# Weight-fold prologue: reassignment of PSUM banks between the small transposes and the product groups, with the tensor-engine order and waits to match

A Trainium2 kernel in raw Bass, reviewed for correctness before it was run.

## The reference

~~~python
import numpy as np
import jax
import jax.numpy as jnp
def _softmax(x, axis=-1):
    return jax.nn.softmax(x, axis=axis)
def _gelu(x):
    return jax.nn.gelu(x, approximate=True)
def _silu(x):
    return jax.nn.silu(x)
def _sigmoid(x):
    return jax.nn.sigmoid(x)
def _layernorm(x, axis=-1, eps=1e-05):
    m = jnp.mean(x, axis=axis, keepdims=True)
    v = jnp.var(x, axis=axis, keepdims=True)
    return (x - m) / jnp.sqrt(v + eps)
def _scatter_add(tgt, idx, src, axis=0):
    return tgt.at[idx].add(src)
def _segment_sum(src, seg, n):
    return jax.ops.segment_sum(src, seg, n)
kernel_name = 'mk_recurrent_d1_jaxref_r4_894da2'
def setup_inputs(seed: int=0):
    np.random.seed(seed)
    _w = jnp.asarray
    def _L0_attn_setup():
        import jax, jax.numpy as jnp
        import numpy as np
        HIDDEN = 512
        KEY = 512
        EPS = 1e-05
        key = jax.random.key(seed)
        k1, k2, k3 = jax.random.split(key, 3)
        B, S = (4, 512)
        x = jax.random.normal(k1, (B, S, HIDDEN), dtype=jnp.float32)
        bq = 1.0 / np.sqrt(HIDDEN)
        qkv = jax.random.uniform(k2, (HIDDEN, KEY * 3), minval=-bq, maxval=bq, dtype=jnp.float32)
        bo = 1.0 / np.sqrt(KEY)
        o_proj = jax.random.uniform(k3, (KEY, HIDDEN), minval=-bo, maxval=bo, dtype=jnp.float32)
        gamma = jnp.ones((HIDDEN,), dtype=jnp.float32)
        beta = jnp.zeros((HIDDEN,), dtype=jnp.float32)
        return {'x': x, 'qkv': qkv, 'o_proj': o_proj, 'gamma': gamma, 'beta': beta}
    _L0_attn_in = _L0_attn_setup()
    def _L0_ffn_setup():
        import jax, jax.numpy as jnp
        import numpy as np
        from jax import lax
        E = 8
        K = 2
        D = 512
        H = 352
        NS = 2
        B, T = (2, 512)
        EPS = 1e-20
        HS = H * NS
        def _silu(v):
            return v * jax.nn.sigmoid(v)
        key = jax.random.key(seed)
        ks = jax.random.split(key, 8)
        s = 0.02
        return {'x': jax.random.normal(ks[0], (B, T, D), jnp.float32), 'router_w': jax.random.normal(ks[1], (E, D), jnp.float32) * 0.006, 'wg': jax.random.normal(ks[2], (E, D, H), jnp.float32) * s, 'wu': jax.random.normal(ks[3], (E, D, H), jnp.float32) * s, 'wd': jax.random.normal(ks[4], (E, H, D), jnp.float32) * s, 'sg': jax.random.normal(ks[5], (D, HS), jnp.float32) * s, 'su': jax.random.normal(ks[6], (D, HS), jnp.float32) * s, 'sd': jax.random.normal(ks[7], (HS, D), jnp.float32) * s}
    _L0_ffn_in = _L0_ffn_setup()
    _d = {'L0_attn_x': _L0_attn_in['x'], 'L0_attn_qkv': _L0_attn_in['qkv'], 'L0_attn_o_proj': _L0_attn_in['o_proj'], 'L0_attn_gamma': _L0_attn_in['gamma'], 'L0_attn_beta': _L0_attn_in['beta'], 'L0_ffn_router_w': _L0_ffn_in['router_w'], 'L0_ffn_wg': _L0_ffn_in['wg'], 'L0_ffn_wu': _L0_ffn_in['wu'], 'L0_ffn_wd': _L0_ffn_in['wd'], 'L0_ffn_sg': _L0_ffn_in['sg'], 'L0_ffn_su': _L0_ffn_in['su'], 'L0_ffn_sd': _L0_ffn_in['sd']}
    _x0 = _d['L0_attn_x']
    _d['L0_attn_x'] = jax.random.normal(jax.random.fold_in(jax.random.key(seed), 1), (4, 1024, 512), dtype=_x0.dtype)
    del _x0
    return _d
def reference(L0_attn_x, L0_attn_qkv, L0_attn_o_proj, L0_attn_gamma, L0_attn_beta, L0_ffn_router_w, L0_ffn_wg, L0_ffn_wu, L0_ffn_wd, L0_ffn_sg, L0_ffn_su, L0_ffn_sd):
    def _L0_attn_ref(x, qkv, o_proj, gamma, beta):
        import jax, jax.numpy as jnp
        import numpy as np
        HIDDEN = 512
        KEY = 512
        EPS = 1e-05
        residual = x
        mu = jnp.mean(x, axis=-1, keepdims=True)
        var = jnp.mean((x - mu) ** 2, axis=-1, keepdims=True)
        x_norm = (x - mu) / jnp.sqrt(var + EPS) * gamma + beta
        q = x_norm @ qkv[:, :KEY]
        k = x_norm @ qkv[:, KEY:2 * KEY]
        v = x_norm @ qkv[:, 2 * KEY:]
        scale = 1.0 / jnp.sqrt(jnp.float32(KEY))
        scores = jnp.einsum('bsk,btk->bst', q, k) * scale
        S_len = x.shape[1]
        causal = jnp.tril(jnp.ones((S_len, S_len), dtype=bool))
        scores = jnp.where(causal[None], scores, -jnp.inf)
        attn = jax.nn.softmax(scores, axis=-1)
        out = attn @ v
        out = out @ o_proj
        return out + residual
    def _L0_ffn_ref(x, router_w, wg, wu, wd, sg, su, sd):
        import jax, jax.numpy as jnp
        import numpy as np
        from jax import lax
        E = 8
        K = 2
        D = 512
        H = 352
        NS = 2
        B, T = (2, 512)
        EPS = 1e-20
        HS = H * NS
        def _silu(v):
            return v * jax.nn.sigmoid(v)
        b, t, d = x.shape
        xf = x.reshape(b * t, d)
        n = xf.shape[0]
        gates = jax.nn.softmax(xf @ router_w.T, axis=-1)
        topv, topi = lax.top_k(gates, K)
        masked = jnp.zeros_like(gates).at[jnp.arange(n)[:, None], topi].set(topv)
        masked = masked / (masked.sum(axis=-1, keepdims=True) + EPS)
        def step(acc, p):
            wg_e, wu_e, wd_e, g_e = p
            y = _silu(xf @ wg_e) * (xf @ wu_e) @ wd_e
            return (acc + y * g_e[:, None], None)
        routed, _ = lax.scan(step, jnp.zeros_like(xf), (wg, wu, wd, masked.T))
        shared = _silu(xf @ sg) * (xf @ su) @ sd
        return (routed + shared).reshape(b, t, d)
    x = L0_attn_x
    xn = _layernorm(x, axis=-1)
    s = _L0_attn_ref(xn, L0_attn_qkv, L0_attn_o_proj, L0_attn_gamma, L0_attn_beta)
    g = _silu(_L0_ffn_ref(xn, L0_ffn_router_w, L0_ffn_wg, L0_ffn_wu, L0_ffn_wd, L0_ffn_sg, L0_ffn_su, L0_ffn_sd))
    x = x + s * g
    return x
_drawn_inputs = setup_inputs
def setup_inputs(seed=0):
    import zlib
    import numpy as np
    out = dict(_drawn_inputs(seed))
    spreads = {'L0_attn_gamma': (1.0, 0.6), 'L0_attn_beta': (0.0, 0.8)}
    factors = {'L0_attn_qkv': 8.0,
     'L0_attn_o_proj': 8.0,
     'L0_ffn_router_w': 4.543,
     'L0_ffn_wg': 3.986,
     'L0_ffn_wu': 3.902,
     'L0_ffn_wd': 3.905}
    for name, (base, spread) in spreads.items():
        noise = np.random.default_rng([zlib.crc32(name.encode()), seed]).standard_normal(out[name].shape)
        drawn = base * np.exp(spread * noise) if base else spread * noise
        out[name] = jnp.asarray(drawn.astype(out[name].dtype))
    for name, factor in factors.items():
        out[name] = (out[name] * factor).astype(out[name].dtype)
    return out
~~~

## The kernel before

This version failed with a data race:

~~~text
PsumBankConflict: PSUM bank conflict (core 0): PE WRITE(bank5) and the earlier Activation READ(bank5) both use PSUM bank 5, partitions 0-31, and nothing orders them: the earlier instruction is Activation instruction #9 and engine PE is only synchronized with Activation instructions through #8. Two engines may not access one 2048-byte PSUM bank within the same 32-partition quadrant at the same time, reads included and whether or not their bytes overlap (here partitions 0-127 on Activation and 0-127 on PE): the bank is one single-ported RAM per partition and the hardware does not arbitrate. On trn2 the NEFF runs to completion and NRT reports TRAINIUM_NC_ERROR_TYPE_PSUM_COLLISION (NRT_EXEC_COMPLETED_WITH_ERR, code 1004), a colliding read can return corrupted data and a colliding Activation or DVE write is mostly dropped; measured for every pairing of a PE write, an Activation read or write and a DVE read or write in one block, clean across quadrants and across banks. Order the two with a semaphore wait, or put them on different banks. (neuron-cc's scheduler fences such pairs, in a pass concourse does not run; Tile serializes the accesses to each PSUM bank.)
Prior Instruction I-6081 : ACT Activation wait:S[fold_group_done]>=6 out=[dt.float16@arena_set+21504:[[104112, 128], [1, 512]]] in=[dt.float32@bank5_set:[[512, 128], [1, 512]], 0, 64, 0] func=ActivationFunctionType.Copy  update:S[fold_hi_done]++1
[cut]
~~~

Parts that the change does not touch are left out, as marked.

~~~python
from contextlib import ExitStack
import concourse.bass as bass
from concourse import mybir
F32, F16 = mybir.dt.float32, mybir.dt.float16
I32, U32 = mybir.dt.int32, mybir.dt.uint32
ALU = mybir.AluOpType
ACT = mybir.ActivationFunctionType
AX = mybir.AxisListType.X
P = 128
S_XN = 64.0
S_W = 256.0
S_H = 16.0
S_QKVO = 64.0
S_FOLD = 16.0
S_Q = 4.0
LN_P = 6.931471805599453
EPS_LN = 1e-5
EPS_GATE = 1e-20
def mixture_attention_kernel(nc, x, qkv, o_proj, gamma, beta, router_w, wg, wu, wd, sg, su, sd, out):
    B, S, D = x.shape
    E, _, H = wg.shape
    N = B * S
    KC = D // P
    NT = N // P
    HC = -(-H // P)
    HP = HC * P
    HR = H - (HC - 1) * P
    NS = sg.shape[1] // H
    SLOT_TILES = 2 * NT + E - 1
    X_FLAT = x.rearrange("b s d -> (b s) d")
    OUT_FLAT = out.rearrange("b s d -> (b s) d")
    ROW = 2 * D + 16
    xn_rows = nc.dram_tensor("xn_rows", [N, ROW], F16, kind="Internal").ap()
    bias_row = nc.dram_tensor("bias_row", [D], F32, kind="Internal").ap()
    shared_rows = nc.dram_tensor("shared_rows", [N, D], F32, kind="Internal").ap()
    slot_rows = nc.dram_tensor("slot_rows", [SLOT_TILES * P, D], F32, kind="Internal").ap()
    folded = nc.dram_tensor("folded", [P, 2 * KC * 2 * D], F16, kind="Internal").ap()
    with ExitStack() as ctx:
        def sb(name, shape, dt):
            return ctx.enter_context(nc.sbuf_tensor(name, shape, dt))
        def sem(name):
            return ctx.enter_context(nc.semaphore(name))
# ... lines 43 to 50 left out
        wide = [ctx.enter_context(nc.psum_tensor(f"pair{i}", [P, 1024], F32)) for i in range(2)]
        banks = [wide[i // 2][:, (i % 2) * 512:(i % 2 + 1) * 512] for i in range(4)]
        banks += [ctx.enter_context(nc.psum_tensor(f"bank{i}", [P, 512], F32)) for i in range(4, 8)]
        mean = sb("mean", [P, NT], F32)
# ... lines 55 to 124 left out
        UNIT_SCALE = 1.0 / (S_XN * S_W)
        H_SCALE = S_H / (S_XN * S_W)
        Y_SCALE = 1.0 / (S_H * S_W)
        Q_SCALE = S_Q / (S_FOLD * S_XN)
        def router_part(part):
            return shared_in[:, 0, :, part, H:H + E]
        DEFERRED = (5, 9, 13, 17, 21, 25)
        USUAL = [n for n in range(NT) if n not in DEFERRED]
        LATE = len(USUAL)
        x_loaded = [sem(f"x_loaded{u}") for u in range(2)]
        fold_stored = sem("fold_stored")
        bias_stored = sem("bias_stored")
        stats_step = sem("stats_step")
        var_ready = sem("var_ready")
        seed_ready = sem("seed_ready")
        root_step = sem("root_step")
        rstd_kept = sem("rstd_kept")
        xn_ready = sem("xn_ready")
        x16_hi = sem("x16_hi")
        x16_lo = sem("x16_lo")
        x_turned = [sem(f"x_turned{u}") for u in range(3)]
        xn_stored = [sem(f"xn_stored{u}") for u in range(2)]
        norm_consts = sem("norm_consts")
        unit_ready = sem("unit_ready")
        unit_step = sem("unit_step")
        x16_unit = sem("x16_unit")
        raw_at = 88 * 1024
        raw_gate, raw_end = carve(raw_at, [KC, NS * H], F32)
        raw_up, raw_end = carve(raw_end, [KC, NS * H], F32)
        raw_down, raw_end = carve(raw_end, [NS, HC, D], F32)
        shared_in_loaded = [sem(f"shared_in_loaded{n}") for n in range(2 * NS)]
        shared_down_loaded = [sem(f"shared_down_loaded{b}") for b in range(NS)]
        shared_hi = sem("shared_w_hi")
        shared_lo = sem("shared_w_lo")
        splits = []
        for b in range(NS):
            for m, raw in enumerate((raw_gate, raw_up)):
                splits.append((shared_in_loaded[2 * b + m], 16, raw[:, :, b * H:(b + 1) * H],
                               lambda part, b=b, m=m: shared_in[:, b, :, part, m * (H + E):m * (H + E) + H]))
        for b in range(NS):
            splits.append((shared_down_loaded[b], 32, raw_down[:, b, 0:HC - 1, :],
                           lambda part, b=b: shared_down[:, b, 0:HC - 1, part, :]))
            splits.append((shared_down_loaded[b], 32, raw_down[0:HR, b, HC - 1, :],
                           lambda part, b=b: shared_down[0:HR, b, HC - 1, part, :]))
        IN_SPLITS = 2 * NS
        def split_hi(act, n):
            loaded, count, src, target = splits[n]
            act.wait_ge(loaded, count)
            nc.scalar.activation(target(0), src, ACT.Copy, scale=S_W).then_inc(shared_hi, 1)
        def split_lo(dve, n):
            loaded, count, src, target = splits[n]
            dve.wait_ge(shared_hi, n + 1)
            nc.vector.scalar_tensor_tensor(target(1), src, S_W, target(0), ALU.mult, ALU.subtract
                                           ).then_inc(shared_lo, 1)
        NORM_CONSTS = 9
        def seed(pool, t, u):
            pool.wait_ge(var_ready, t + 1)
            pool.tensor_tensor(root_seed[:, u, :], variances[:, u, :], minus_half[:, :],
                               ALU.pow).then_inc(seed_ready, 1)
        def stats(dve, t):
            u = t % 2
            dve.wait_ge(x_loaded[u], (t // 2 + 1) * 16)
            nc.vector.bn_stats(moments[:, u, :], xb[u]).then_inc(stats_step, 1)
            wait_apart(dve, stats_step, 3 * t + 1, norm_consts, NORM_CONSTS)
            nc.vector.bn_aggr(mean_var[:, u, :], moments[:, u, :]).then_inc(stats_step, 1)
            dve.wait_ge(stats_step, 3 * t + 2)
            nc.vector.scalar_tensor_tensor(variances[:, u, :], var_slope[:, :], mean_var[:, u, 1:2], var_floor[:, :],
                                           ALU.mult, ALU.add).then_inc(var_ready, 1)
            nc.vector.tensor_copy(mean[:, t:t + 1], mean_var[:, u, 0:1]).then_inc(stats_step, 1)
        def normalise(dve, t):
            u = t % 2
            v, s = nc.vector, root_seed[:, u, :]
            dve.wait_ge(seed_ready, t + 1)
            v.tensor_tensor(root[:, 0, :], s, s, ALU.mult).then_inc(root_step, 1)
            dve.wait_ge(root_step, 3 * t + 1)
            v.tensor_tensor(root[:, 1, :], root[:, 0, :], variances[:, u, :], ALU.mult).then_inc(root_step, 1)
            dve.wait_ge(root_step, 3 * t + 2)
            v.tensor_scalar(root[:, 0, :], root[:, 1, :], -0.5, 1.5, ALU.mult, ALU.add).then_inc(root_step, 1)
            dve.wait_ge(root_step, 3 * t + 3)
            v.tensor_tensor(kept[:, t, :], root[:, 0, :], s, ALU.mult).then_inc(rstd_kept, 1)
            dve.wait_ge(rstd_kept, t + 1)
            v.tensor_scalar(xb[u], xb[u], mean_var[:, u, 0:1], kept[:, t, 1:2], ALU.subtract, ALU.mult
                            ).then_inc(xn_ready, 1)
        def keep_x_high(u):
            nc.scalar.copy(x16[u][:, 0:D], xb[u]).then_inc(x16_hi, 1)
        def x_low(pool, t):
            u = t % 2
            pool.wait_ge(rstd_kept, t + 1)
            pool.tensor_tensor(factor[:, 0:1], kept[:, t, 1:2], variances[:, u, 1:2], ALU.mult).then_inc(unit_step, 1)
            pool.wait_ge(unit_step, 2 * t + 1)
            pool.tensor_tensor(factor[:, 1:2], factor[:, 0:1], kept[:, t, 0:1], ALU.mult).then_inc(unit_step, 1)
            pool.wait_ge(unit_step, 2 * t + 2)
            pool.tensor_scalar(unit[:, t, :], unit_scales[:, :], factor[:, 1:2], None, ALU.mult).then_inc(unit_ready, 1)
            pool.wait_ge(unit_ready, t + 1)
            pool.wait_ge(x16_hi, t + 1)
            pool.tensor_copy(x16[u][:, 2 * D:2 * D + 4].bitcast(F32), unit[:, t, :]).then_inc(x16_unit, 1)
            pool.wait_ge(x16_unit, t + 1)
            pool.tensor_tensor(x16[u][:, D:2 * D], xb[u], x16[u][:, 0:D], ALU.subtract).then_inc(x16_lo, 1)
            pool.wait_ge(x16_lo, t + 1)
        def turn_x16(sp, t):
            sp.wait_ge(x16_lo, t + 1)
            sp.dma_start_transpose(xt[t % 3].rearrange("p s c t -> p (s c) t"),
                                   x16[t % 2][:, 0:2 * D]).then_inc(x_turned[t % 3], 16)
        def store_x16(sp, t):
            u = t % 2
            sp.wait_ge(x16_lo, t + 1)
            sp.dma_start(xn_rows[t * P:(t + 1) * P, :].bitcast(U32), x16[u].bitcast(U32)).then_inc(xn_stored[u], 16)
        PARTS = ((0, 0), (0, 1), (1, 0))
        def fold_programs():
            w_qkv, at = carve(0, [KC, 3 * D], F32)
            w_o, at = carve(at, [KC, D], F32)
            turned, at = carve(at, [2, KC, 2, D], F16)
            v_split, at = carve(at, [KC, 2, D], F16)
            v_turned, at = carve(at, [2, KC, D], F16)
            o_split, at = carve(at, [KC, 2, D], F16)
            fold, at = carve(at, [2, KC, 2, D], F16)
            assert at <= raw_at
            rw, at = carve(raw_end, [D], F32)
            ident, at = carve(at, [P], F32)
            affine_rows, at = carve(at, [P], F32)
            gamma_fold, at = carve(at, [KC], F32)
            beta_rows, at = carve(at, [D], F32)
            weighed, at = carve(at, [D], F32)
            beta_hi, at = carve(at, [KC, 2], F16)
            ab_sum, at = carve(at, [KC], F32)
            ab, at = carve(at, [2, KC], F32)
            ab_hi, at = carve(at, [2, KC, 2], F16)
            uw, at = carve(at, [2, KC], F32)
            assert at <= routed_end
            SMALL = 4
            small = banks[SMALL]
            rw_in = small[:, 0:KC * E].rearrange("p (c e) -> p c e", c=KC)
            affine_in = small[:, KC * E:KC * E + 2 * KC].rearrange("p (a c) -> p a c", a=2)
            ab_at = KC * E + 2 * KC
            ab_in = small[:, ab_at:ab_at + 2 * KC].rearrange("p (n s) -> p n s", s=2)
            uw_at = ab_at + 2 * KC
            S_AB = 16.0
            zeroed = sem("fold_zeroed")
            ident_ready = sem("ident_ready")
            q_loaded = [sem(f"q_loaded{n}") for n in range(KC)]
            k_loaded = [sem(f"k_loaded{i}") for i in range(2)]
            v_loaded = [sem(f"v_loaded{i}") for i in range(2)]
            rest_loaded = sem("o_beta_loaded")
            small_loaded = sem("small_loaded")
            small_turned = sem("small_turned")
            v_moved = [sem(f"v_moved{i}") for i in range(2)]
            affine_kept = sem("affine_kept")
            group_done = sem("fold_group_done")
            hi_done = sem("fold_hi_done")
            lo_done = sem("fold_lo_done")
            small_step = sem("fold_small_step")
            ab_done = sem("ab_done")
            uw_done = sem("uw_done")
            bias_made = sem("bias_made")
            turns = [("turn", m, n) for m in range(2) for n in range(KC)]
            products = [("product", m, n) for m in range(2) for n in range(KC)]
            on_pe = turns + products
            groups = (turns + [("split_v", 2, k) for k in range(KC)] + products[:1]
                      + [("split_o", 0, k) for k in range(KC)] + products[1:])
            bank_of = list(range(2 * KC)) + [5, 6, 7, 0, 1, 2, 3, 5]
            def made(kind, m, n):
                return groups.index((kind, m, n)) + 1
            def group_target(g):
                kind, m, n = groups[g]
                if kind == "turn":
                    return turned[:, m, n], S_QKVO
                if kind == "split_v":
                    return v_split[:, n], S_QKVO
                if kind == "split_o":
                    return o_split[:, n], S_QKVO
                return fold[:, m, n], gamma_fold[:, n:n + 1]
            def group_source(g):
                kind, m, n = groups[g]
                if kind == "split_v":
                    return w_qkv[:, n, 2 * D:3 * D]
                if kind == "split_o":
                    return w_o[:, n, :]
                return banks[bank_of[on_pe.index(groups[g])]][:, :]
            def sync(sp):
                q_rows = qkv.rearrange("(c p) n -> p c n", p=P)
                for n in range(KC):
                    cols = slice(n * P, (n + 1) * P)
                    sp.dma_start(w_qkv[:, :, cols], q_rows[:, :, cols]).then_inc(q_loaded[n], 16)
                for i in range(2):
                    cols = slice(D + i * D // 2, D + (i + 1) * D // 2)
                    sp.dma_start(w_qkv[:, :, cols], q_rows[:, :, cols]).then_inc(k_loaded[i], 16)
                sp.dma_start(xb[0], X_FLAT[0:P, :]).then_inc(x_loaded[0], 16)
                for i in range(2):
                    rows = slice(i * KC // 2, (i + 1) * KC // 2)
                    sp.dma_start(w_qkv[:, rows, 2 * D:3 * D], q_rows[:, rows, 2 * D:3 * D]).then_inc(v_loaded[i], 16)
                sp.dma_start(beta_rows, beta.partition_broadcast(P)).then_inc(rest_loaded, 16)
                sp.dma_start(w_o, o_proj.rearrange("(c p) n -> p c n", p=P)).then_inc(rest_loaded, 16)
                sp.dma_start(xb[1], X_FLAT[P:2 * P, :]).then_inc(x_loaded[1], 16)
                def load_in(n):
                    b, m = n // 2, n % 2
                    raw, w = ((raw_gate, sg), (raw_up, su))[m]
                    sp.dma_start(raw[:, :, b * H:(b + 1) * H],
                                 w.rearrange("(c p) n -> p c n", p=P)[:, :, b * H:(b + 1) * H]
                                 ).then_inc(shared_in_loaded[n], 16)
                load_in(0)
                for k in range(KC):
                    sp.wait_ge(lo_done, made("split_v", 2, k))
                    sp.dma_start_transpose(v_turned[:, :, :, k * P:(k + 1) * P].rearrange("p s c t -> p (s c) t"),
                                           v_split[:, k].rearrange("p s n -> p (s n)")).then_inc(v_moved[k // 2], 16)
                for n in range(1, 2 * NS):
                    load_in(n)
                for b in range(NS):
                    rows, whole = sd[b * H:(b + 1) * H, :], (HC - 1) * P
                    sp.dma_start(raw_down[:, b, 0:HC - 1, :], rows[0:whole, :].rearrange("(c p) n -> p c n", p=P)
                                 ).then_inc(shared_down_loaded[b], 16)
                    sp.dma_start(raw_down[0:HR, b, HC - 1, :], rows[whole:H, :]).then_inc(shared_down_loaded[b], 16)
                for t in range(2):
                    turn_x16(sp, t)
                for t in range(2):
                    store_x16(sp, t)
            def sync_stores(sp):
                for m in range(2):
                    sp.wait_ge(lo_done, made("product", m, KC - 1))
                    sp.dma_start(folded[:, m * KC * 2 * D:(m + 1) * KC * 2 * D],
                                 fold[:, m].rearrange("p c s d -> p (c s d)")).then_inc(fold_stored, 16)
                sp.wait_ge(bias_made, 2)
                sp.dma_start(bias_row.rearrange("(c p) -> p c", p=P), bias_v[:, :],
                             allow_slow_non_contiguous=True).then_inc(bias_stored, 16)
            def gpsimd(pool):
                pool.memset(ident, 0.0).then_inc(zeroed, 1)
                pool.wait_ge(zeroed, 1)
                pool.affine_select(out=ident, in_=ident, compare_op=ALU.not_equal, fill=1.0, base=0,
                                   pattern=[[-1, P]], channel_multiplier=1).then_inc(ident_ready, 1)
                if HR < P:
                    pool.wait_ge(ident_ready, 1)
                    pool.memset(shared_down[HR:P, :, HC - 1], 0.0).then_inc(zeroed, 1)
                    pool.wait_ge(zeroed, 2)
                set_ = [0]
                for to, value in ((minus_half[:, :], -0.5),
                                  (var_slope[:, 0:1], 1.0), (var_slope[:, 1:2], (1.0 + EPS_LN) / (S_XN * S_XN)),
                                  (var_floor[:, 0:1], EPS_LN), (var_floor[:, 1:2], EPS_LN * EPS_LN / (S_XN * S_XN)),
                                  (unit_scales[:, 0:1], UNIT_SCALE * S_XN), (unit_scales[:, 1:2], H_SCALE * S_XN),
                                  (x16[0][:, 2 * D:ROW], 0.0), (x16[1][:, 2 * D:ROW], 0.0)):
                    pool.memset(to, value).then_inc(norm_consts, 1)
                    set_[0] += 1
                    pool.wait_ge(norm_consts, set_[0])
                assert set_[0] == NORM_CONSTS
                for t in range(2):
                    seed(pool, t, t)
                    x_low(pool, t)
            def tensor(pe):
                def turn(m, n):
                    pe.wait_ge(q_loaded[n] if m == 0 else k_loaded[n // 2], 16)
                    for k in range(KC):
                        last = pe.transpose(banks[m * KC + n][:, k * P:(k + 1) * P],
                                            w_qkv[:, k, m * D + n * P:m * D + (n + 1) * P], ident)
                    last.then_inc(group_done, 1)
                def turn_small():
                    pe.wait_ge(small_loaded, 48)
                    pe.wait_ge(lo_done, made("turn", 1, 0))
                    for c in range(KC):
                        pe.transpose(small[:, c * E:(c + 1) * E], rw[0:E, c * P:(c + 1) * P], ident[0:E, 0:E])
                    pe.transpose(small[:, KC * E:KC * E + 2 * KC], affine_rows[0:2 * KC, :],
                                 ident[0:2 * KC, 0:2 * KC]).then_inc(small_turned, 1)
                def product(m, n):
                    bank = banks[bank_of[on_pe.index(("product", m, n))]]
                    q = m * KC + n
                    if m == 1:
                        pe.wait_ge(v_moved[n // 2], 32)
                    if KC - 1 <= q < 2 * KC - 1:
                        pe.wait_ge(ab_done, q - KC + 2)
                    if q == 2 * KC - 1:
                        pe.wait_ge(lo_done, made("product", 0, 0))
                    for c in range(KC):
                        if n == 0:
                            pe.wait_ge(lo_done, made("turn", 1, c) if m == 0 else made("split_o", 0, c))
                        for i, (a, b) in enumerate(PARTS):
                            left, right = ((turned[:, 0, c, a], turned[:, 1, c, b]) if m == 0 else
                                           (v_turned[:, a, c], o_split[:, c, b]))
                            last = pe.matmul(bank[:, :], left[:, n * P:(n + 1) * P], right,
                                             start=(c == 0 and i == 0), stop=(c == KC - 1 and i == 2))
                    last.then_inc(group_done, 1)
                def beta_products():
                    pe.wait_ge(small_step, 3)
                    pe.wait_ge(lo_done, made("split_v", 2, KC - 1))
                    for n in range(KC):
                        at, cols = ab_at + 2 * n, slice(n * P, (n + 1) * P)
                        for k in range(KC):
                            pe.matmul(small[:, at:at + 2], v_split[:, k, 0, cols], beta_hi[:, k, :],
                                      start=(k == 0), stop=False)
                            last = pe.matmul(small[:, at:at + 1], v_split[:, k, 1, cols], beta_hi[:, k, 0:1],
                                             start=False, stop=(k == KC - 1))
                    last.then_inc(ab_done, 1)
                def bias_folds():
                    pe.wait_ge(small_step, 7)
                    for side, weights in enumerate((turned[:, 1], o_split)):
                        for n in range(KC):
                            at = uw_at + (side * KC + n) * 2
                            cols = slice(n * P, (n + 1) * P)
                            for c in range(KC):
                                pe.matmul(small[:, at:at + 2], weights[:, c, 0, cols], ab_hi[:, side, c, :],
                                          start=(c == 0), stop=False)
                                last = pe.matmul(small[:, at:at + 1], weights[:, c, 1, cols], ab_hi[:, side, c, 0:1],
                                                 start=False, stop=(c == KC - 1))
                    last.then_inc(uw_done, 1)
                pe.wait_ge(ident_ready, 1)
                for m in range(2):
                    for n in range(KC):
                        turn(m, n)
                turn_small()
                for n in range(KC):
                    product(0, n)
                for n in range(KC):
                    if n == KC - 1:
                        bias_folds()
                    product(1, n)
                    if n == 0:
                        beta_products()
            def banks_free(pe, b):
                pe.wait_ge(lo_done, made("product", 1, 0) if b == 0 else made("product", 1, 2))
            def scalar(act):
                act.dma_start(rw[0:E, :], router_w).then_inc(small_loaded, 16)
                act.dma_start(affine_rows[0:KC, :], gamma.rearrange("(c p) -> c p", p=P)).then_inc(small_loaded, 16)
                act.dma_start(affine_rows[KC:2 * KC, :], beta.rearrange("(c p) -> c p", p=P)).then_inc(small_loaded, 16)
                def high(kind, m, n):
                    g = groups.index((kind, m, n))
                    if kind == "split_v":
                        act.wait_ge(v_loaded[n // 2], 16)
                    elif kind == "split_o":
                        act.wait_ge(rest_loaded, 32)
                    else:
                        act.wait_ge(group_done, on_pe.index(groups[g]) + 1)
                    to, scale = group_target(g)
                    if (kind, m, n) == ("product", 0, 0):
                        act.wait_ge(affine_kept, 4)
                    nc.scalar.activation(to[:, 0, :], group_source(g), ACT.Copy, scale=scale).then_inc(hi_done, 1)
                def keep_small():
                    act.wait_ge(small_turned, 1)
                    nc.scalar.activation(router_part(0), rw_in, ACT.Copy, scale=S_W).then_inc(affine_kept, 1)
                    nc.scalar.activation(affine[:, :, :], affine_in, ACT.Copy).then_inc(affine_kept, 1)
                    nc.scalar.activation(gamma_fold, affine_in[:, 0, :], ACT.Copy, scale=S_FOLD / (S_QKVO * S_QKVO)
                                         ).then_inc(affine_kept, 1)
                    nc.scalar.activation(gamma_q[:, :], affine_in[:, 0, :], ACT.Copy, scale=Q_SCALE
                                         ).then_inc(affine_kept, 1)
                for m in range(2):
                    for n in range(KC):
                        high("turn", m, n)
                for k in range(KC):
                    high("split_v", 2, k)
                keep_small()
                high("product", 0, 0)
                for k in range(KC):
                    high("split_o", 0, k)
                act.wait_ge(xn_ready, 1)
                keep_x_high(0)
                for n in range(1, KC):
                    high("product", 0, n)
                high("product", 1, 0)
                split_hi(act, 0)
                split_hi(act, 1)
                act.wait_ge(xn_ready, 2)
                keep_x_high(1)
                high("product", 1, 1)
                high("product", 1, 2)
                split_hi(act, 2)
                high("product", 1, 3)
                split_hi(act, 3)
            def vector(dve):
                v = nc.vector
                def low(kind, m, n):
                    g = groups.index((kind, m, n))
                    dve.wait_ge(hi_done, g + 1)
                    to, scale = group_target(g)
                    v.scalar_tensor_tensor(to[:, 1, :], group_source(g), scale, to[:, 0, :],
                                           ALU.mult, ALU.subtract).then_inc(lo_done, 1)
                def beta_row(n):
                    dve.wait_ge(rest_loaded, 32)
                    v.tensor_tensor_reduce(weighed, banks[n][:, :], beta_rows, S_AB, 0.0, ALU.mult, ALU.add,
                                           accum_out=ab[:, 0, n:n + 1]).then_inc(ab_done, 1)
                def split_small():
                    dve.wait_ge(affine_kept, 4)
                    v.scalar_tensor_tensor(router_part(1), rw_in, S_W, router_part(0), ALU.mult, ALU.subtract
                                           ).then_inc(small_step, 1)
                    v.tensor_scalar(beta_hi[:, :, 0], affine[:, 1, :], S_AB, None, ALU.mult).then_inc(small_step, 1)
                    dve.wait_ge(small_step, 2)
                    v.scalar_tensor_tensor(beta_hi[:, :, 1], affine[:, 1, :], S_AB, beta_hi[:, :, 0],
                                           ALU.mult, ALU.subtract).then_inc(small_step, 1)
                def split_ab():
                    dve.wait_ge(ab_done, KC + 1)
                    v.tensor_reduce(ab_sum, ab_in, AX, ALU.add).then_inc(small_step, 1)
                    dve.wait_ge(small_step, 4)
                    v.tensor_scalar(ab[:, 1, :], ab_sum, 1.0 / S_QKVO, None, ALU.mult).then_inc(small_step, 1)
                    dve.wait_ge(small_step, 5)
                    v.tensor_copy(ab_hi[:, :, :, 0], ab).then_inc(small_step, 1)
                    dve.wait_ge(small_step, 6)
                    v.tensor_tensor(ab_hi[:, :, :, 1], ab, ab_hi[:, :, :, 0], ALU.subtract).then_inc(small_step, 1)
                def keep_bias():
                    dve.wait_ge(uw_done, 1)
                    v.tensor_reduce(uw.rearrange("p a c -> p (a c)"),
                                    small[:, uw_at:uw_at + 4 * KC].rearrange("p (n s) -> p n s", s=2),
                                    AX, ALU.add).then_inc(small_step, 1)
                    dve.wait_ge(small_step, 8)
                    v.scalar_tensor_tensor(bias_q[:, :], uw[:, 0, :], S_Q / (S_AB * S_QKVO),
                                           affine[:, 0, :], ALU.mult, ALU.mult).then_inc(bias_made, 1)
                    v.tensor_scalar(bias_v[:, :], uw[:, 1, :], S_Q / (S_AB * S_QKVO), None, ALU.mult
                                    ).then_inc(bias_made, 1)
                for m in range(2):
                    for n in range(KC):
                        low("turn", m, n)
                stats(dve, 0)
                for k in range(KC):
                    low("split_v", 2, k)
                split_small()
                beta_row(0)
                beta_row(1)
                normalise(dve, 0)
                low("product", 0, 0)
                for k in range(KC):
                    low("split_o", 0, k)
                beta_row(2)
                low("product", 0, 1)
                beta_row(3)
                low("product", 0, 2)
                stats(dve, 1)
                low("product", 0, 3)
                low("product", 1, 0)
                split_ab()
                split_lo(dve, 0)
                normalise(dve, 1)
                split_lo(dve, 1)
                low("product", 1, 1)
                low("product", 1, 2)
                split_lo(dve, 2)
                low("product", 1, 3)
# ... lines 554 to 576 left out
        HALF = 512
        TH, NH = HALF // P, S // HALF
        QT = S // P
# ... lines 580 to 611 left out
        def expert_stages(fold):
            fold_sync, fold_stores, fold_gpsimd, fold_tensor, fold_banks_free, fold_scalar, fold_vector = fold
            assert NT == KC * E and KC == 4 and HC == 3 and NS == 2
            g_banks, u_banks = (banks[0], banks[2]), (banks[1], banks[3])
            y_bank, logit_bank = (banks[4], banks[6]), (banks[5], banks[7])
            rank_bank, count_bank, token_bank = banks[5], banks[7], banks[5]
            late_logits_done = sem("late_logits_done")
            late_logits_kept = sem("late_logits_kept")
# ... lines 620 to 644 left out
            SPLIT_STEPS = LATE - 2
            assert SPLIT_STEPS >= E * HC
            FULL = [s for s in range(SPLIT_STEPS) if len(normal_in(s)) < 2]
# ... lines 648 to 660 left out
            W = SLOT_TILES
            RING = 3
            PARTS_HOT = 4
            TG = NT // PARTS_HOT
            def tables_at(at, end, *kinds):
                made = []
                for shape, dt in kinds:
                    v, at = carve(at, shape, dt)
                    made.append(v)
                assert at <= end
                return made, at
            xb_size, in_size = D * 4, 2 * H * 4
            by_token, per_tile = ([NT, E], F32), ([NT], F32)
# ... lines 674 to 699 left out
            CONSTS = 8
# ... lines 701 to 789 left out
            ROUTING = LATE - 2
# ... lines 791 to 821 left out
            T = SLOT_TILES
# ... lines 823 to 828 left out
            y_bufs, index = (y_out, y_late), (index0, index1)
            slot_y_bank = banks[4], banks[6]
            index_ready = sem("index_ready")
            slot_unit_kept = sem("slot_unit_kept")
# ... lines 833 to 850 left out
            with nc.Block() as block:
                @block.sync
                def _(sp):
# ... lines 854 to 882 left out
                    def store_y(t):
                        n = t if t < 0 else (USUAL + list(DEFERRED))[t]
                        sp.wait_ge(y_ready, t + 1)
                        sp.dma_start(shared_rows[n * P:(n + 1) * P, :], y_out).then_inc(y_stored, 16)
# ... lines 887 to 1138 left out
                def _(act):
# ... lines 1140 to 1145 left out
                    def silu(n, b):
                        act.wait_ge(gu_done, n + 1)
                        wait(act, h_lo, n - 1)
                        t = (USUAL + list(DEFERRED))[n // 2]
                        nc.scalar.activation(sbuf[b], g_banks[b][:, 0:H], ACT.Silu,
                                             scale=unit[:, t, 0:1]).then_inc(silu_done, 1)
# ... lines 1152 to 1233 left out
                def _(dve):
                    v = nc.vector
                    def hidden(n, b):
                        dve.wait_ge(silu_done, n + 1)
                        t = (USUAL + list(DEFERRED))[n // 2]
                        v.scalar_tensor_tensor(sbuf[b], u_banks[b][:, 0:H], unit[:, t, 1:2], sbuf[b],
                                               ALU.mult, ALU.mult).then_inc(h_ready, 1)
# ... lines 1241 to 1306 left out
        def stage4():
            ORDER = list(range(1, QT, 2)) + list(range(QT - 2, -1, -2))
            QG = NH * KC
            PG = QG + QT
            BEGIN_GROUP, END_GROUP = {3: 0, 6: 1, 9: 2, 11: 3, 13: 4}, {5: 0, 8: 1, 11: 2, 13: 3}
            BEGIN_STEP, END_STEP = {1: 5, 3: 6, 5: 7}, {0: 4, 3: 5, 5: 6, 7: 7}
# ... lines 1313 to 1316 left out
            X_AHEAD = 4
# ... lines 1318 to 1329 left out
            assert at <= early_at
            pv_banks = banks[4], banks[5]
            proj_banks = banks[6], banks[7], banks[0], banks[1], banks[2], banks[3]
            SOFT = 1.0 / (S_Q * S_XN * float(D) ** 0.5)
            causal_zeroed = sem("causal_zeroed")
# ... lines 1335 to 1687 left out
_INS = ['L0_attn_x', 'L0_attn_qkv', 'L0_attn_o_proj', 'L0_attn_gamma', 'L0_attn_beta', 'L0_ffn_router_w',
        'L0_ffn_wg', 'L0_ffn_wu', 'L0_ffn_wd', 'L0_ffn_sg', 'L0_ffn_su', 'L0_ffn_sd']
_OUTS = [((4, 1024, 512), 'float32')]
def kernel(**inputs):
# ... lines 1692 to 1697 left out
    for name in _INS:
        a = _np.ascontiguousarray(inputs[name])
        arrays[f"in_{name}_dram"] = a
        args.append(nc.dram_tensor(f"in_{name}_dram", a.shape, _mybir.dt.from_np(a.dtype), kind="ExternalInput").ap())
    for i, (shape, dtype) in enumerate(_OUTS):
        dt = _mybir.dt.from_np(_np.dtype(dtype))
        args.append(nc.dram_tensor(f"out_{i}_dram", shape, dt, kind="ExternalOutput").ap())
# ... lines 1705 to 1709 left out
~~~

## The change

The fold prologue transposes the q and k weights into all eight PSUM banks, then multiplies the split weights into banks that the vector engine has already drained. The change gives the first and last products bank 4, whose transpose is drained by the time the first product may start. The small router/affine/bias workspace moves to bank 5. The small transposes now run after the first product and wait for the second k transpose to be drained, which should remove the reported bank conflict without delaying the first product.

~~~diff
--- before.py
+++ after.py
@@ -250,10 +250,9 @@
             ab, at = carve(at, [2, KC], F32)
             ab_hi, at = carve(at, [2, KC, 2], F16)
             uw, at = carve(at, [2, KC], F32)
             assert at <= routed_end
-            SMALL = 4
-            small = banks[SMALL]
+            small = banks[5]
             rw_in = small[:, 0:KC * E].rearrange("p (c e) -> p c e", c=KC)
             affine_in = small[:, KC * E:KC * E + 2 * KC].rearrange("p (a c) -> p a c", a=2)
             ab_at = KC * E + 2 * KC
             ab_in = small[:, ab_at:ab_at + 2 * KC].rearrange("p (n s) -> p n s", s=2)
@@ -280,9 +279,9 @@
             products = [("product", m, n) for m in range(2) for n in range(KC)]
             on_pe = turns + products
             groups = (turns + [("split_v", 2, k) for k in range(KC)] + products[:1]
                       + [("split_o", 0, k) for k in range(KC)] + products[1:])
-            bank_of = list(range(2 * KC)) + [5, 6, 7, 0, 1, 2, 3, 5]
+            bank_of = list(range(2 * KC)) + [4, 6, 7, 0, 1, 2, 3, 4]
             def made(kind, m, n):
                 return groups.index((kind, m, n)) + 1
             def group_target(g):
                 kind, m, n = groups[g]
@@ -375,9 +374,9 @@
                                             w_qkv[:, k, m * D + n * P:m * D + (n + 1) * P], ident)
                     last.then_inc(group_done, 1)
                 def turn_small():
                     pe.wait_ge(small_loaded, 48)
-                    pe.wait_ge(lo_done, made("turn", 1, 0))
+                    pe.wait_ge(lo_done, made("turn", 1, 1))
                     for c in range(KC):
                         pe.transpose(small[:, c * E:(c + 1) * E], rw[0:E, c * P:(c + 1) * P], ident[0:E, 0:E])
                     pe.transpose(small[:, KC * E:KC * E + 2 * KC], affine_rows[0:2 * KC, :],
                                  ident[0:2 * KC, 0:2 * KC]).then_inc(small_turned, 1)
@@ -425,11 +424,12 @@
                 pe.wait_ge(ident_ready, 1)
                 for m in range(2):
                     for n in range(KC):
                         turn(m, n)
-                turn_small()
                 for n in range(KC):
                     product(0, n)
+                    if n == 0:
+                        turn_small()
                 for n in range(KC):
                     if n == KC - 1:
                         bias_folds()
                     product(1, n)
~~~

## The check

The check is the build for the chip, then a run in the instruction-level simulator with its race detector on. The run must end, and the outputs must be finite and agree with the reference within bounds. The ways it can end:

A. it passes
B. a data race: two accesses to the same memory (SBUF, PSUM or DRAM) that nothing orders, a PSUM bank conflict among them
C. a semaphore race: a wait that different increments can meet, or an increment or clear that is not ordered with a wait and can change what the wait sees
D. deadlock or hang: instructions wait on each other for ever, whether the build finds the cycle, the simulator stops, or the run times out
E. NaN or inf turns up in an output or on the way
F. wrong values: finite, but they differ from the reference by more than the check allows
G. a read of memory that was never written or still holds another tile's data, or an access out of bounds
H. the build refuses the kernel: no space, an operand or instruction that the hardware rules do not allow, or a check of the builder such as low-precision accumulation
I. the chip stops the program with an error

## The review, before the run

`lo_done` counts by group: turns 1–8, split_v 9–12, product(0,0) 13, split_o 14–17, product(0,1..3) 18–20, product(1,0..3) 21–24.

**The reported conflict.** product(0,0) now writes bank 4, last used by turn(1,0). Its first matmul follows `lo_done >= 5`. The DVE low of that group waits `hi_done` first, so both the ACT and DVE reads of bank 4 are ordered. This conflict is closed.

**Small bank 5.** `turn_small` waits `made("turn", 1, 1)` = 6. product(0,0) has already waited for 8 at c=3, so the bank is free.
- ACT reads it after `small_turned`, and DVE after `affine_kept >= 4`.
- `beta_products` waits `small_step >= 3`, and `bias_folds` waits `small_step >= 7`. Both follow the earlier reads.
- Each `start` clears written bits only over finished groups. Safe.

**Other product banks.**
- Banks 6 and 7 were drained at `lo_done >= 8`.
- product(1,3) reuses bank 4 after `made("product", 0, 0)` = 13. Safe.

**Deadlock.** product(0,0) needs only the turns. ACT `keep_small` waits for `turn_small`, which waits for nothing later on ACT. The `group_done` order is unchanged, because `turn_small` does not increment it. No cycle found.

**Banks 0–3, least trusted.** `beta_row(n)` reads `banks[n]` on DVE and increments `ab_done`. Products 3..6 overwrite banks 0..3 after `pe.wait_ge(ab_done, q - KC + 2)`, which asks for 1, 2, 3, 4.

`beta_products` also ends with `last.then_inc(ab_done, 1)`, on PE. It runs directly after product(1,0), before product(1,1) and product(1,2) wait.
- product(1,1) waits `ab_done >= 3` to protect bank 2 from `beta_row(2)`. The count of 3 can be beta_row 0, 1, 2, or beta_row 0, 1 plus PE's own increment.
- product(1,2) waits for 4 to protect bank 3. The count of 4 can be beta_row 0, 1, 2 plus PE.

Another wait might still order these. At product(1,0) PE has `lo_done >= 17`, the last split_o. On DVE `beta_row(2)` comes after that low, so it is not covered. `beta_products` waits only `small_step >= 3` and `lo_done >= 12`, both earlier. `v_moved` is older still. PE's increment and `beta_row(2)` are therefore concurrent, and the wait does not identify which increment met it.

Timing is probably benign. One 512-wide DVE pass should finish before PE completes three wide and 32 narrow matmuls. Nothing enforces that. A detector reasoning from order would report an ambiguous wait on `ab_done`, or a bank 2 conflict between PE and DVE. `split_ab` waits for all `KC + 1` increments and is unambiguous.

**Hand-over to the next stage.** `logit_bank` starts at bank 5 and `y_bank` at bank 4.
- `fold_banks_free` covers only banks 0–3 and whatever was drained by 21 or 23.
- The last reader of bank 5 is now `keep_bias` on DVE, called in code not shown, after low product(1,3). If it follows the last shared split, the first logit write to bank 5 may be unordered with it. The PSUM page of the Trainium skill says two engines may not touch one bank and quadrant together, even at disjoint columns.
- Bank 4 looks safer, since y matmuls should follow a DVE hidden step.

**Numerics and shapes.** Scales, splits and slices are unchanged. The small columns end at `uw_at + 16` = 64, inside one bank. No new unwritten reads were found.

The changed lines are sound for the conflict they target. The run now reaches the shared `ab_done` count, which the earlier failure hid.

Chances: A 35%, B 23%, C 35%, D 2%, E 1%, F 2%, G 1%, H 1%, I 0%.

Forecast: C

## The result

The version failed with a data race.

~~~text
RaceCondition: Single-core race (core 0)
WRITE(arena) without proper synchronization with prior op WRITE(arena) which is DVE instruction #20, but this WRITE is only synchronized with DVE instructions through #18.
Prior Instruction I-6993 : DVE TENSOR_TENSOR_REDUCE wait:S[o_beta_loaded]>=32 out=[dt.float32@arena_set+32516:[[52056, 128], [1, 512]], dt.float32@arena_set+33036:[[52056, 128], [1, 1]]] in=[dt.float32@pair0_set:[[1024, 128], [1, 512]], dt.float32@arena_set+32004:[[52056, 128], [1, 512]], 0, 16] isa_opcode=174 verify=True op_name=TENSOR_TENSOR_REDUCE rd1_en=True subdim=0 shape=CustomDveShape.TTSS imm2=0.0 row=1 perf_max=0 stateful=False 
Current Instruction I-6995 : DVE TENSOR_TENSOR_REDUCE wait:S[o_beta_loaded]>=32 out=[dt.float32@arena_set+32516:[[52056, 128], [1, 512]], dt.float32@arena_set+33037:[[52056, 128], [1, 1]]] in=[dt.float32@pair0_set+512:[[1024, 128], [1, 512]], dt.float32@arena_set+32004:[[52056, 128], [1, 512]], 0, 16] isa_opcode=174 verify=True op_name=TENSOR_TENSOR_REDUCE rd1_en=True subdim=0 shape=CustomDveShape.TTSS imm2=0.0 row=1 perf_max=0 stateful=False 
~~~

## The repair

A later version passed the same check. Against the failing version:

~~~diff
--- before.py
+++ after.py
@@ -402,19 +402,19 @@
                     pe.wait_ge(small_step, 3)
                     pe.wait_ge(lo_done, made("split_v", 2, KC - 1))
                     for n in range(KC):
                         at, cols = ab_at + 2 * n, slice(n * P, (n + 1) * P)
                         for k in range(KC):
                             pe.matmul(small[:, at:at + 2], v_split[:, k, 0, cols], beta_hi[:, k, :],
                                       start=(k == 0), stop=False)
                             last = pe.matmul(small[:, at:at + 1], v_split[:, k, 1, cols], beta_hi[:, k, 0:1],
                                              start=False, stop=(k == KC - 1))
-                    last.then_inc(ab_done, 1)
+                    last.then_inc(uw_done, 1)
                 def bias_folds():
                     pe.wait_ge(small_step, 7)
                     for side, weights in enumerate((turned[:, 1], o_split)):
                         for n in range(KC):
                             at = uw_at + (side * KC + n) * 2
                             cols = slice(n * P, (n + 1) * P)
                             for c in range(KC):
                                 pe.matmul(small[:, at:at + 2], weights[:, c, 0, cols], ab_hi[:, side, c, :],
                                           start=(c == 0), stop=False)
@@ -488,57 +488,59 @@
                 v = nc.vector
                 def low(kind, m, n):
                     g = groups.index((kind, m, n))
                     dve.wait_ge(hi_done, g + 1)
                     to, scale = group_target(g)
                     v.scalar_tensor_tensor(to[:, 1, :], group_source(g), scale, to[:, 0, :],
                                            ALU.mult, ALU.subtract).then_inc(lo_done, 1)
                 def beta_row(n):
                     dve.wait_ge(rest_loaded, 32)
+                    wait(dve, ab_done, n)
                     v.tensor_tensor_reduce(weighed, banks[n][:, :], beta_rows, S_AB, 0.0, ALU.mult, ALU.add,
                                            accum_out=ab[:, 0, n:n + 1]).then_inc(ab_done, 1)
                 def split_small():
                     dve.wait_ge(affine_kept, 4)
                     v.scalar_tensor_tensor(router_part(1), rw_in, S_W, router_part(0), ALU.mult, ALU.subtract
                                            ).then_inc(small_step, 1)
                     v.tensor_scalar(beta_hi[:, :, 0], affine[:, 1, :], S_AB, None, ALU.mult).then_inc(small_step, 1)
                     dve.wait_ge(small_step, 2)
                     v.scalar_tensor_tensor(beta_hi[:, :, 1], affine[:, 1, :], S_AB, beta_hi[:, :, 0],
                                            ALU.mult, ALU.subtract).then_inc(small_step, 1)
                 def split_ab():
-                    dve.wait_ge(ab_done, KC + 1)
+                    dve.wait_ge(ab_done, KC)
+                    dve.wait_ge(uw_done, 1)
                     v.tensor_reduce(ab_sum, ab_in, AX, ALU.add).then_inc(small_step, 1)
                     dve.wait_ge(small_step, 4)
                     v.tensor_scalar(ab[:, 1, :], ab_sum, 1.0 / S_QKVO, None, ALU.mult).then_inc(small_step, 1)
                     dve.wait_ge(small_step, 5)
                     v.tensor_copy(ab_hi[:, :, :, 0], ab).then_inc(small_step, 1)
                     dve.wait_ge(small_step, 6)
                     v.tensor_tensor(ab_hi[:, :, :, 1], ab, ab_hi[:, :, :, 0], ALU.subtract).then_inc(small_step, 1)
                 def keep_bias():
-                    dve.wait_ge(uw_done, 1)
+                    dve.wait_ge(uw_done, 2)
                     v.tensor_reduce(uw.rearrange("p a c -> p (a c)"),
                                     small[:, uw_at:uw_at + 4 * KC].rearrange("p (n s) -> p n s", s=2),
                                     AX, ALU.add).then_inc(small_step, 1)
                     dve.wait_ge(small_step, 8)
                     v.scalar_tensor_tensor(bias_q[:, :], uw[:, 0, :], S_Q / (S_AB * S_QKVO),
                                            affine[:, 0, :], ALU.mult, ALU.mult).then_inc(bias_made, 1)
                     v.tensor_scalar(bias_v[:, :], uw[:, 1, :], S_Q / (S_AB * S_QKVO), None, ALU.mult
                                     ).then_inc(bias_made, 1)
                 for m in range(2):
                     for n in range(KC):
                         low("turn", m, n)
                 stats(dve, 0)
                 for k in range(KC):
                     low("split_v", 2, k)
                 split_small()
                 beta_row(0)
+                normalise(dve, 0)
                 beta_row(1)
-                normalise(dve, 0)
                 low("product", 0, 0)
                 for k in range(KC):
                     low("split_o", 0, k)
                 beta_row(2)
                 low("product", 0, 1)
                 beta_row(3)
                 low("product", 0, 2)
                 stats(dve, 1)
                 low("product", 0, 3)
~~~

## Which parts matter

Each of these was run through the same check:

- the repair without its part at lines 517 to 517 (from `dve.wait_ge(uw_done, 1)`) of the failing version: passed the check
- the repair without its part at lines 534 to 535 (from `beta_row(1)`) of the failing version: passed the check
- only the part of the repair at lines 497 to 497 (from `v.tensor_tensor_reduce(weighed, banks[n][:, :], beta_rows, S_AB, 0.0, `) of the failing version: failed with a semaphore race ("SemaphoreRace: PE (I-2062) increments semaphore 159:ab_done from 4 to 5 and is not ordered after DVE (I-7024)'s wait for it >= 3, which can be met by DVE (I-13107) (incremented it to 3) and also by this update: on hardware the wait may pass after either.")
- the repair without its part at lines 411 to 411 (from `last.then_inc(ab_done, 1)`) of the failing version: failed with a semaphore race ("SemaphoreRace: PE (I-2062) increments semaphore 159:ab_done from 4 to 5 and is not ordered after DVE (I-7024)'s wait for it >= 3, which can be met by DVE (I-13108) (incremented it to 3) and also by this update: on hardware the wait may pass after either.")
- the repair without its part at lines 508 to 508 (from `dve.wait_ge(ab_done, KC + 1)`) of the failing version: deadlocked ("DeadlockException: Deadlock detected! / simulate(): machine quiescent with 67 timeline(s) still parked — deadlock: /   core 0 I-13101: parked on DeviceAcquire { device: Engine { engine: Activation, component: WAIT_STAGE }, role: OTHER, parts: DeviceParts { mask: 65535, mode: 0 } }")
- only the part of the repair at lines 411 to 411 (from `last.then_inc(ab_done, 1)`) of the failing version: failed with a data race, as before

## Why

The fault is in `beta_row`, which the change did not touch. All four calls give `v.tensor_tensor_reduce` the same elementwise output, `weighed`, carved once as `[D]`. Of the two outputs, only the second, `ab[:, 0, n:n + 1]`, differs between calls. The only wait is `dve.wait_ge(rest_loaded, 32)`, which concerns DMA and says nothing about an earlier `beta_row`.

The message names this pair. Both instructions write `arena_set+32516` for 512 elements. Their second outputs are adjacent words (33036 and 33037), and their PSUM inputs are `pair0_set` and `pair0_set+512`, which are banks 0 and 1. They are therefore `beta_row(0)` and `beta_row(1)`, called back to back.

The numbers agree, counting DVE instructions from 1:
- turn lows: 1–8
- `stats(dve, 0)`: 9–12
- split_v lows: 13–16
- `split_small`: 17–19
- `beta_row(0)`: 20

The last DVE wait on a DVE result before `beta_row(1)` is `dve.wait_ge(small_step, 2)`. The second `small_step` increment is on #18. Hence "only synchronized with DVE instructions through #18".

By the same reading, `beta_row(3)` is unordered after `beta_row(2)`: the only wait between them that is not on DMA is the `hi_done` wait in `low("product", 0, 1)`, and nothing in its chain depends on `beta_row(2)`. `beta_row(2)` is covered because `normalise` waits on later DVE results. Only the first pair was reported.

The cure for the reported race is `wait(dve, ab_done, n)`, which makes each call wait for the one before it. It does not stand alone. With only this part, the check reports that the new wait for 3 "can be met by DVE (I-13107) (incremented it to 3) and also by this update", the update being PE's increment at the end of `beta_products`. PE waits for 2 in `product(1, 0)` before that increment, so the waits for 1 and 2 cannot be met by it, but the wait for 3 can.

Moving PE's increment to `uw_done` leaves `beta_row` as the only incrementer of `ab_done`. It also makes PE's waits for 3 and 4, in `product(1, 1)` and `product(1, 2)`, mean `beta_row(2)` and `beta_row(3)`. Leaving that part out brought the semaphore race back. That part alone left the data race as before.

The `split_ab` edit follows from the move. In DVE order `split_ab` comes after all four `beta_row` calls, which now supply four increments. `KC + 1` is 5, and nothing later adds another. The run without this edit deadlocked, which fits; its printed line names a parked Activation instruction, not the DVE wait itself.

Two parts are not needed by the check. With `keep_bias` left at `dve.wait_ge(uw_done, 1)` it passed: in the shown body of `vector`, `keep_bias` can only be called after `low("product", 1, 3)`, whose group PE finishes after `bias_folds`. Without the move of `normalise(dve, 0)` it also passed. Dropping both at once is not run.

The repair keeps the new bank map and the place of `turn_small`, and passes, so the change under review was sound. The race was already in the earlier version, which stopped on the bank conflict first.

Not settled: whether the failing version, with only the `weighed` overlap removed (four buffers, say; not run), would be rejected for PE's own waits on `ab_done`. The semaphore race shown names a DVE wait that the repair added.

## On a chip

Nothing shown proves harm from the reported race: no printed line reads `weighed`, so the order of two writes to it would not reach a result; this rests on the code, some of which is left out. The neighbouring `ab_done` count is more serious, since PE's own increment could let PE overwrite bank 2 while DVE still reads it, and the Trainium skill's PSUM page says such a collision raises an error and can corrupt the read. That second harm is read from the code and was not observed in a run.

## The review in hindsight

The review chose C for the PE increment on `ab_done`. By the code that is a real weakness, and this repair, with its new wait on `ab_done`, failed unless the increment was moved, but it is not what stopped this version.

The slip is in "`beta_row(n)` reads `banks[n]` on DVE and increments `ab_done`". The call was treated only as a reader of PSUM, and its two outputs were never listed. Listing them shows `weighed` as one carve shared by four calls, with `beta_row(0)` and `beta_row(1)` adjacent and nothing but a DMA wait between them. `normalise` in the same file waits on `root_step` between DVE steps that touch one buffer, a visible sign that this code does not treat DVE program order as enough.

The B chance was attached to PSUM conflicts between engines, so a race of one engine with itself was not considered.

The review's finding that the changed lines are sound was right, and the repaired version keeps them. Its worry about the hand-over of bank 5 is also closed by that pass. Its account of how PE's increment can stand in for `beta_row(2)` matches the semaphore race in the partial runs, although the tool there names a DVE wait rather than PE's.

## What to carry to other kernels

When a fix removes the first race a checker reported, re-read the untouched neighbours too, because the earlier stop may have hidden other races. List every output of each instruction, throwaway elementwise outputs included, and look for a wait between two writes of one scratch buffer even on one engine. Before adding a wait on a semaphore, list all who increment it; if a second engine does, the count may not say whose work is finished, and moving that increment means every total that counted it must move too.
